# A change to a kernel

A Trainium2 kernel in raw Bass. Each change is traced through the code before it is run; then its result is given, and at the end why.

## The inputs

From the reference program:

~~~python
kernel_name = 'mk_conv_attn_hybrid_d2_conv_nhwc128_8b78d5'
~~~

The reference program's inputs, by name, type and shape:

~~~text
x: float32 [4, 32, 128, 128]
L0_conv_key_w: float32 [1, 16, 16, 9, 2]
L0_conv_key_skip_w: float32 [1, 16]
L0_conv_key_skip_b: float32 [16]
L0_conv_query_w: float32 [1, 16, 16, 9, 2]
L0_conv_query_skip_w: float32 [1, 16]
L0_conv_query_skip_b: float32 [16]
L0_conv_value_w: float32 [1, 16, 16, 9, 2]
L0_conv_value_skip_w: float32 [1, 16]
L0_conv_value_skip_b: float32 [16]
L0_conv_proj_w: float32 [16, 1, 32, 17, 2]
L0_conv_proj_skip_w: float32 [16, 1]
L0_conv_proj_skip_b: float32 [1]
L0_conv_norm1_g: float32 [1]
L0_conv_norm1_b: float32 [1]
L0_conv_attn_norm_g: float32 [1]
L0_conv_attn_norm_b: float32 [1]
L0_conv_norm2_g: float32 [1]
L0_conv_norm2_b: float32 [1]
L0_conv_mixer_w1: float32 [1, 1, 32, 17, 2]
L0_conv_mixer_skip_w1: float32 [1, 1]
L0_conv_mixer_skip_b1: float32 [1]
L0_conv_mixer_norm_g1: float32 [1]
L0_conv_mixer_norm_b1: float32 [1]
L0_conv_mixer_w2: float32 [1, 1, 32, 17, 2]
L0_conv_mixer_skip_w2: float32 [1, 1]
L0_conv_mixer_skip_b2: float32 [1]
L0_conv_mixer_norm_g2: float32 [1]
L0_conv_mixer_norm_b2: float32 [1]
L0_conv_mixer_out_g: float32 [1]
L0_conv_mixer_out_b: float32 [1]
L1_attn_rotation_params: float32 [16384]
L1_attn_entangle_params: float32 [16384]
L1_attn_Wq: float32 [128, 128]
L1_attn_Wk: float32 [128, 128]
L1_attn_Wv: float32 [128, 128]
L1_ffn_router_w: float32 [128, 8]
L1_ffn_router_b: float32 [8]
L1_ffn_expert_w: float32 [8, 128, 128]
L1_ffn_expert_b: float32 [8, 128]
~~~

## The kernel

This version passes the check below. Parts that the changes do not touch are left out, as marked.

~~~python
from contextlib import ExitStack
import numpy as np
import concourse.bass as bass
from concourse import mybir
F32 = mybir.dt.float32
F32R = mybir.dt.float32r
F16 = mybir.dt.float16
ALU = mybir.AluOpType
ACT = mybir.ActivationFunctionType
AX = mybir.AxisListType
P = 128
NB, NT, NH, NW = 4, 32, 128, 128
# ... lines 13 to 55 left out
    low = np.zeros((ROWS, K17))
# ... lines 57 to 59 left out
    low[0, 0] = 1
# ... lines 61 to 103 left out
        self.before, self.per = self.n, per
# ... lines 105 to 119 left out
def memory(nc, ctx, where):
# ... lines 121 to 149 left out
        m.rows, m.cols, m.batch, m.low, m.var = tab('rows', FM), tab('cols', FM), tab('batch'), tab('low'), tab('var')
# ... lines 151 to 276 left out
    with ExitStack() as l2:
        m.lnH = sb(l2, "normed_high", [P, RING, GRP, P], F16)
        m.lnL = sb(l2, "normed_low", [P, RING, GRP, P], F16)
        m.ln = sb(l2, "normed", [P, 4, GRP, D])
# ... lines 281 to 291 left out
def stage_tokens(nc, held, m, ins, const):
    s = semaphores(nc, held, "tokens", "dft tables x0 x1 x2 x3 weights cleared scalars v sums averaged added rooted split "
                                       "first copied spread picked fixed high low second evicted wready wturned wcopied")
# ... lines 295 to 312 left out
    with nc.Block() as block:
# ... lines 314 to 341 left out
        def _(act):
# ... lines 343 to 386 left out
            for lo, hi in chunks:
# ... lines 388 to 391 left out
                e.then_inc(s.high, 1)
# ... lines 393 to 447 left out
        def _(vec):
# ... lines 449 to 488 left out
            def low(i):
                lo, hi = chunks[i]
                vec.wait_ge(s.high, i + 1)
                for b in range(NB):
                    t = slice(NT * b, NT * b + NT)
                    e = vec.scalar_tensor_tensor(out=m.h33L[:, t, lo:hi], in0=m.half33[:, t, lo:hi], scalar=m.col[:, 16 + b:17 + b],
                                                 in1=m.h33H[:, t, lo:hi], op0=ALU.mult, op1=ALU.subtract)
                e.then_inc(s.low, 1)
# ... lines 497 to 551 left out
def stage_modes(nc, held, m):
    s = semaphores(nc, held, "modes", "v modes weights high turned copied gram upper lower spread")
# ... lines 554 to 558 left out
    with nc.Block() as block:
        @block.vector
        def _(vec):
# ... lines 562 to 583 left out
            vec.drain().then_inc(s.high, 1)
# ... lines 585 to 664 left out
        def _(pe):
            pe.wait_ge(s.high, 1)
# ... lines 667 to 942 left out
def stage_inverse(nc, held, m, kind, mix=None, ins=None):
    s = semaphores(nc, held, "inverse_" + kind, "in0 in1 in2 in3 v sized rooted total scaled turned high low first bhigh "
# ... lines 945 to 1002 left out
    with nc.Block() as block:
# ... lines 1004 to 1042 left out
        def _(pe):
            def first(q):
                if q == 0:
                    pe.wait_ge(s.high, len(COEF_BANKS))
# ... lines 1047 to 1079 left out
            for r, xs in enumerate(COEF_BANKS):
                if r >= 6:
                    pe.wait_ge(s.high, r - 5)
# ... lines 1083 to 1099 left out
        def _(act):
# ... lines 1101 to 1126 left out
            for r, xs in enumerate(COEF_BANKS):
                act.wait_ge(s.turned, r + 1)
                n = len(xs)
                act.activation(m.coefH[:, :, xs[0]:xs[0] + n], turned(r), ACT.Copy, scale=up[0:FM] if kind == 'proj' else 1.0).then_inc(s.high, 1)
# ... lines 1131 to 1155 left out
        def _(vec):
# ... lines 1157 to 1219 left out
            for r, xs in enumerate(COEF_BANKS):
                vec.wait_ge(s.high, r + 1)
                n = len(xs)
                dst, high = (t[:, :, xs[0]:xs[0] + n] for t in (m.coefL, m.coefH))
                vec.scalar_tensor_tensor(out=dst, in0=turned(r), scalar=up[0:FM] if kind == 'proj' else 1.0, in1=high,
# ... lines 1225 to 1570 left out
def turn_at(n, low):
    return {2: 2 + 2 * low, 3: 10 + low, 4: 21 + low}.get(n, (n - 4) * KT + 14 + 2 * low)
def norm_at(n, i):
    return {1: i // 2 - 1, 2: 6 + i, 3: 14 + i, 4: 24 + i}.get(n, (n - 4) * KT + 18 + 2 * i)
def norms_at(n):
    return {1: 1, 2: 12, 3: 20, 4: 30}.get(n, (n - 4) * KT + 28)
# ... lines 1577 to 1595 left out
def stage_attention(nc, held, m, ins, f):
    s = semaphores(nc, held, "attn", "scored inner outer high low valued left_a left_b split prepared pool_v turned "
# ... lines 1598 to 1617 left out
    with nc.Block() as block:
        @block.tensor
        def _(pe):
# ... lines 1621 to 1636 left out
            def values(t):
                c, k = divmod(t, KT)
                par = c // QN % 2
                pe.wait_ge(s.high, t + 1)
# ... lines 1641 to 1705 left out
            def turn_next(t):
                pe.wait_ge(f.normed, t + 1)
# ... lines 1708 to 1770 left out
        def _(act):
# ... lines 1772 to 1783 left out
            def normed_next(t):
# ... lines 1785 to 1788 left out
                e.then_inc(f.normed, 1)
            def high_next(t):
                act.wait_ge(f.turned, t + 1)
                act.copy(m.lnH[:, t], banked(m, t % 2)).then_inc(f.high, 1)
# ... lines 1793 to 1832 left out
        def _(vec):
# ... lines 1834 to 1936 left out
            def low_next(t):
                vec.wait_ge(f.high, t + 1)
# ... lines 1939 to 1958 left out
            for t in range(STEPS):
# ... lines 1960 to 1963 left out
                vec.tensor_copy(m.wH[:, t % DEEP, :], m.wt[:, t % 2, :]).then_inc(s.high, 1)
                if k == LEAD - 2 and c:
                    leave(c - 1)
                vec.wait_ge(s.high, t + 1)
# ... lines 1968 to 2031 left out
            for _ in row_variance(vec, chain, m, LAST, f.factor):
                pass
            steps = gate_algebra(vec, chain, m, f, 0, [0])
            next(steps)
            vec.wait_ge(f.rooted, 2)
            row_shift(vec, chain, m, LAST, f.factor)
            for _ in steps:
                pass
        @block.gpsimd
        def _(pool):
            done = 0
            def after(e):
                nonlocal done
                done += 1
                e.then_inc(s.pool_v, 1)
                pool.wait_ge(s.pool_v, done)
            def prepare(n, i):
                if n >= 2 * QN and i == 0:
                    pool.wait_ge(s.valued, KT * QN * (n // QN - 1))
                par, g = n // QN % 2, i // 4
                img, tile = n * PERQ + 4 * g, n % QN * PERQ + 4 * g
                cols = slice(0, D - 1)
                x, t = m.b[:, img:img + 4, cols], m.centred[:, g, :, cols]
                high, low = m.vH[:, par, tile:tile + 4, cols], m.vL[:, par, tile:tile + 4, cols]
                if i % 4 == 0:
                    after(pool.tensor_tensor(t, x, over(m.fk[:, 0, img:img + 4], 2, D - 1), ALU.subtract))
                elif i % 4 == 1:
                    after(pool.tensor_tensor(t, t, over(m.fk[:, 1, img:img + 4], 2, D - 1), ALU.mult))
                elif i % 4 == 2:
                    after(pool.tensor_copy(high, t))
                else:
                    pool.tensor_tensor(low, t, high, ALU.subtract).then_inc(s.prepared, 1)
                    pool.wait_ge(s.prepared, 2 * n + g if n else 1)
            def split(c, i):
                h, part = i // 2, slice(i // 2 * 512, i // 2 * 512 + 512)
                if i == 0 and c:
                    _, filled, _, u = side(('result', c - 1, 2))
                    pool.wait_ge(filled, u + 1)
                if i % 2 == 0:
                    pool.wait_ge((s.left_a, s.left_b)[h], c + 1)
                    after(pool.tensor_copy(m.oH[:, part], m.oS[:, part]))
                else:
                    pool.tensor_tensor(m.oL[:, part], m.oS[:, part], m.oH[:, part], ALU.subtract).then_inc(s.split, 1)
            for i in range(4):
                prepare(0, i)
            pool.wait_ge(s.prepared_v, 1)
            for n in range(1, QN + 1):
                for i in range(8):
                    prepare(n, i)
            pool.memset(m.bias, 0.0).then_inc(f.cleared, 1)
            for c in range(1, CHUNKS):
                for k in range(KT):
                    if c == CHUNKS - 1 and k == 4:
                        pool.wait_ge(s.low, c * KT + k + 1)
                        pool.memset(m.ln[:, :, :, D - 1:D], 1.0).then_inc(f.ones, 1)
                    if k < 4:
                        pool.wait_ge(s.low, c * KT + k + 1)
                        split(c - 1, k)
                    if c + QN < CHUNKS and 4 <= k < 12:
                        pool.wait_ge(s.low, c * KT + k + 1)
                        prepare(c + QN, k - 4)
            for i in range(4):
                split(CHUNKS - 1, i)
        @block.sync
        def _(sp):
            for c in range(CHUNKS):
                sp.wait_ge(s.norms, 2 * c + 2)
                if c >= 2:
                    sp.wait_ge(s.scored, KT * (c - 1))
                for src, dst in ((m.rowH, m.qH), (m.rowL, m.qL)):
                    sp.dma_start(dst[D - 1:D, c % 2, :].rearrange("p (i t) -> p i t", i=PERQ), src[:, c % 4, :])\
                        .then_inc(row[c % 2], 16)
                if c == 2:
                    with nc.allow_non_contiguous_dma(reason="weights of the experts, once"):
                        sp.dma_start(m.w8[:, 0:EC].rearrange("p (e c) -> p e c", e=EXPERTS),
                                     ins['L1_ffn_expert_w'].rearrange("e d c -> d e c")).then_inc(f.loaded, 16)
                        sp.dma_start(m.w8[:, EC:], ins['L1_ffn_router_w']).then_inc(f.loaded, 16)
                        sp.wait_ge(f.cleared, 1)
                        sp.dma_start(m.bias[D - 1:D, 0:EC].rearrange("p (e c) -> p e c", e=EXPERTS),
                                     ins['L1_ffn_expert_b'].unsqueeze(0)).then_inc(f.biased, 16)
# ... lines 2112 to 2117 stand in the diff
    prep, pieces, exps = {}, {}, {}
    for k in range(1, len(BATCHES)):
        at, slots = first[k - 1] * GRP, BATCHES[k - 1] * GRP
        parts = min(7, slots // 5)
        spread = slots - 1 - parts - DELAY - 1
        for i in range(BATCHES[k]):
            prep.setdefault(at + i * spread // BATCHES[k], []).append(first[k] + i)
        for i in range(parts):
            pieces[at + slots - 1 - parts + i] = (k, parts)
        exps[at + slots - parts] = k
    return first, prep, pieces, exps
def gate_algebra(vec, c, m, s, k, first):
    n = BATCHES[k] * GRP
    up, down = m.wsize[:, 4:5], m.wsize[:, 5:6]
    logit, ex, cnt, win = (x[:, 0:n, :] for x in (m.logit, m.ex, m.cnt, m.win))
    gate, top, total = m.gate[:, first[k] * GRP:first[k] * GRP + n, :], m.g1[:, 0, 0:n], m.g1[:, 1, 0:n]
    vec.wait_ge(s.logits, first[k] + BATCHES[k])
    wide = m.ps[6 if k else 2][:, 0:n * 2 * EXPERTS].rearrange("p (t c e) -> p t c e", c=2, e=EXPERTS)
    c.step(vec.tensor_scalar(logit, wide[:, :, 0], down, None, ALU.mult))
    vec.scalar_tensor_tensor(out=logit, in0=wide[:, :, 1], scalar=down, in1=logit, op0=ALU.mult, op1=ALU.add)\
        .then_inc(s.copied, 1)
    vec.wait_ge(s.copied, k + 1)
    c.step(vec.tensor_reduce(top, logit, AX.X, ALU.max))
    vec.tensor_tensor(ex, logit, over(top, 2, EXPERTS), ALU.subtract).then_inc(s.shifted, 1)
    c.step(vec.tensor_copy(cnt, over(m.rank, 1, n)))
    for d in range(1, EXPERTS):
        ahead, later = slice(0, EXPERTS - d), slice(d, EXPERTS)
        c.step(vec.tensor_tensor(win[:, :, ahead], logit[:, :, ahead], logit[:, :, later], ALU.is_ge))
        c.step(vec.tensor_tensor(cnt[:, :, ahead], cnt[:, :, ahead], win[:, :, ahead], ALU.subtract))
        c.step(vec.tensor_tensor(cnt[:, :, later], cnt[:, :, later], win[:, :, ahead], ALU.add))
        yield
    vec.wait_ge(s.exp, k + 1)
    c.step(vec.scalar_tensor_tensor(out=gate, in0=cnt, scalar=1.5, in1=ex, op0=ALU.is_lt, op1=ALU.mult))
    c.step(vec.tensor_reduce(total, gate, AX.X, ALU.add))
    c.step(vec.tensor_scalar(total, total, up, None, ALU.mult))
    c.step(vec.reciprocal(total, total))
    vec.tensor_tensor(gate, gate, over(total, 2, EXPERTS), ALU.mult).then_inc(s.gates, 1)
    yield
def ffn_semaphores(nc, held):
    return semaphores(nc, held, "ffn", "loaded cleared biased v factor rooted weights ones normed turned high low logits "
                      "shifted exp copied gates squared floored tile_d tile_a chain scaled halved paired result "
                      "stored0 stored1")
def stage_ffn(nc, held, m, out, s):
    out_img = out.rearrange("b t h w -> h (b t) w")
    stored = [s.stored0, s.stored1]
    first, prep, pieces, exps = batch_plan()
    batch_of = [k for k, n in enumerate(BATCHES) for _ in range(n)]
    DBANK, ABANK = [2, 3, 7], [4, 5]
    order = []
    for n in range(NI + 1):
        order += [(n, 0), (n - 1, 2), (n, 1), (n - 1, 3)]
    order = [(n, e) for n, e in order if 0 <= n < NI]
    place = {key: i for i, key in enumerate(order)}
    with nc.Block() as block:
        @block.sync
        def _(sp):
            for g in range(NG):
                sp.wait_ge(s.result, (g + 1) * GRP)
                sp.dma_start(out_img[:, g * GRP:g * GRP + GRP, :], m.y[:, g % 2]).then_inc(stored[g % 2], 16)
            for u in (0, 1):
                sp.wait_ge(stored[u], NG // 2 * 16)
        @block.tensor
        def _(pe):
            def turn(t):
                pe.wait_ge(s.normed, t + 1)
                reached(pe, s.low, t - 1)
                for j in range(GRP):
                    mm = pe.transpose(m.ps[t % 2][:, j * P:j * P + P], m.ln[:, t % 4, j, :], m.ident)
                mm.then_inc(s.turned, 1)
            def logit(t):
                k = batch_of[t]
                pe.wait_ge(s.low, t + 1)
                if t == first[k]:
                    reached(pe, s.copied, k)
                for j in range(GRP):
                    at = ((t - first[k]) * GRP + j) * 2 * EXPERTS
                    part, cols = m.ps[6][:, at:at + 2 * EXPERTS], slice(EXPERTS * D, EXPERTS * D + 2 * EXPERTS)
                    pe.matmul(part, m.lnH[:, t % RING, j, :], m.w8H[:, cols], start=True, stop=False)
                    mm = pe.matmul(part[:, 0:EXPERTS], m.lnL[:, t % RING, j, :], m.w8H[:, cols][:, 0:EXPERTS],
                                   start=False, stop=True)
                mm.then_inc(s.logits, 1)
            def expert(n):
                t, j = divmod(n, GRP)
                pe.wait_ge(s.low, t + 1)
                for h, bank in ((0, m.ps[DBANK[n % 3]]), (1, m.ps[ABANK[n % 2]])):
                    if h == 0 and n >= 3:
                        pe.wait_ge(s.chain, place[n - 3, 3] + 1)
                    if h == 1 and n >= 2:
                        pe.wait_ge(s.scaled, n - 1)
                    cols = slice(512 * h, 512 * h + 512)
                    pe.matmul(bank, m.lnH[:, t % RING, j, :], m.w8H[:, cols], start=True, stop=False)
                    pe.matmul(bank, m.lnH[:, t % RING, j, :], m.w8L[:, cols], start=False, stop=False)
                    pe.matmul(bank, m.lnL[:, t % RING, j, :], m.w8H[:, cols], start=False, stop=True)\
                        .then_inc((s.tile_d, s.tile_a)[h], 1)
            for n in range(NI):
                expert(n)
                for t in prep.get(n - DELAY, []):
                    logit(t)
                for t in prep.get(n - 2, []):
                    turn(t)
        @block.scalar
        def _(act):
            def normed(t, tiles):
                reached(act, s.turned, t - 3)
                for j in tiles:
                    img = t * GRP + j
                    e = act.activation(m.ln[:, t % 4, j, 0:D - 1], m.b[:, img, 0:D - 1], ACT.Identity,
                                       scale=m.fac[:, 1, img:img + 1], bias=m.fac[:, 2, img:img + 1])
                if tiles[-1] == GRP - 1:
                    e.then_inc(s.normed, 1)
            def high(t):
                act.wait_ge(s.turned, t + 1)
                if t >= RING:
                    act.wait_ge(s.tile_a, (t - RING + 1) * GRP)
                act.copy(m.lnH[:, t % RING], banked(m, t % 2)).then_inc(s.high, 1)
            def exps_of(k):
                act.wait_ge(s.shifted, k + 1)
                part = m.ex[:, 0:BATCHES[k] * GRP, :]
                act.activation(part, part, ACT.Exp).then_inc(s.exp, 1)
            def scaled(n):
                act.wait_ge(s.tile_a, n + 1)
                act.wait_ge(s.gates, batch_of[n // GRP] + 1)
                if n >= 3:
                    act.wait_ge(s.halved, n - 2)
                for e in range(4):
                    o = act.activation(m.pb[:, n % 3, e, :], m.ps[ABANK[n % 2]][:, e * D:e * D + D], ACT.Copy,
                                       scale=m.gate[:, n, 4 + e:5 + e])
                o.then_inc(s.scaled, 1)
            for n in range(NI):
                scaled(n)
# ... lines 2248 to 2256 stand in the diff
        def _(vec):
            c = Chain(vec, s.v)
            def low(t):
                vec.wait_ge(s.high, t + 1)
                vec.tensor_tensor(m.lnL[:, t % RING], banked(m, t % 2), m.lnH[:, t % RING], ALU.subtract).then_inc(s.low, 1)
            def add(n, e):
                if not 0 <= n < NI:
                    return
                if e == 0:
                    vec.wait_ge(s.tile_d, n + 1)
                    vec.wait_ge(s.gates, batch_of[n // GRP] + 1)
                    if n >= 4:
                        vec.wait_ge(s.result, n - 3)
                    acc = m.b[:, n, :]
                else:
                    vec.wait_ge(s.chain, place[n, e - 1] + 1)
                    acc = m.u[:, n % 4, :]
                vec.scalar_tensor_tensor(out=m.u[:, n % 4, :], in0=m.ps[DBANK[n % 3]][:, e * D:e * D + D],
                                         scalar=m.gate[:, n, e:e + 1], in1=acc, op0=ALU.mult, op1=ALU.add)\
                    .then_inc(s.chain, 1)
            work = None
            for n in range(NI + 1):
                if n in pieces:
                    k, parts = pieces[n]
                    work = work or gate_algebra(vec, c, m, s, k, first)
                    for _ in range(-(-8 // parts)):
                        next(work, None)
                    if n + 1 not in pieces:
                        for _ in work:
                            pass
# ... lines 2287 to 2296 stand in the diff
                if n < NI:
                    pool.wait_ge(s.scaled, n + 1)
                    if n >= 2:
                        pool.wait_ge(s.paired, n - 1)
                    pool.tensor_tensor(m.half[:, n % 2], m.pb[:, n % 3, 0:2], m.pb[:, n % 3, 2:4], ALU.add).then_inc(s.halved, 1)
                if 0 <= n - 1 < NI:
                    v = n - 1
                    pool.wait_ge(s.halved, v + 1)
                    if v >= 2:
                        pool.wait_ge(s.result, v - 1)
                    pool.tensor_tensor(m.one[:, v % 2], m.half[:, v % 2, 0], m.half[:, v % 2, 1], ALU.add).then_inc(s.paired, 1)
                if 0 <= n - 2 < NI:
                    v = n - 2
                    g, j = divmod(v, GRP)
                    pool.wait_ge(s.paired, v + 1)
                    pool.wait_ge(s.chain, place[v, 3] + 1)
                    if j == 0 and g >= 2:
                        pool.wait_ge(stored[g % 2], g // 2 * 16)
                    pool.tensor_tensor(m.y[:, g % 2, j, :], m.one[:, v % 2], m.u[:, v % 4, :], ALU.add).then_inc(s.result, 1)
def build(nc, ins, const, where, out, upto=99):
    with ExitStack() as ctx:
        mix = nc.dram_tensor("mixed_scratch", (NI, NH, NW), F32, kind="Internal").ap()
        m = memory(nc, ctx, where)
        held, ffn = [], []
        stages = [
            lambda: stage_tokens(nc, held, m, ins, const),
            lambda: stage_modes(nc, held, m),
            lambda: stage_scores(nc, held, m),
            lambda: stage_mix(nc, held, m, mix),
            lambda: stage_inverse(nc, held, m, 'proj', mix=mix, ins=ins),
            lambda: stage_factors(nc, held, m),
            lambda: stage_inverse(nc, held, m, 'mix1', ins=ins),
            lambda: stage_mixer(nc, held, m),
            lambda: stage_inverse(nc, held, m, 'mix2'),
            lambda: stage_maps(nc, held, m, ins),
            lambda: stage_attention(nc, held, m, ins, ffn[0]),
            lambda: stage_ffn(nc, held, m, out, ffn[0]),
        ]
        for i, stage in enumerate(stages[:upto]):
            if i == 6:
                nc.clear_and_free_semaphores(held)
                held.clear()
                nc.all_engine_barrier()
                ffn.append(ffn_semaphores(nc, held))
            stage()
NAMES = ['x'] + SCALARS + [
    'L0_conv_key_w', 'L0_conv_key_skip_w', 'L0_conv_key_skip_b', 'L0_conv_query_w', 'L0_conv_query_skip_w',
    'L0_conv_query_skip_b', 'L0_conv_value_w', 'L0_conv_value_skip_w', 'L0_conv_value_skip_b', 'L0_conv_proj_w',
    'L0_conv_proj_skip_w', 'L0_conv_mixer_w1', 'L0_conv_mixer_w2', 'L1_attn_rotation_params',
    'L1_attn_entangle_params', 'L1_attn_Wq', 'L1_attn_Wk', 'L1_attn_Wv', 'L1_ffn_router_w', 'L1_ffn_router_b',
    'L1_ffn_expert_w', 'L1_ffn_expert_b']
def kernel(**inputs):
    import concourse.bacc as bacc
    from concourse.bass_utils import run_bass_kernel_spmd
    nc = bacc.Bacc("TRN2", target_bir_lowering=False, num_devices=1)
    arrays, ins = {}, {}
    for name in NAMES:
        a = np.ascontiguousarray(inputs[name])
        arrays[f"in_{name}"] = a
        ins[name] = nc.dram_tensor(f"in_{name}", a.shape, mybir.dt.from_np(a.dtype), kind="ExternalInput").ap()
    table, where = tables()
    arrays["tables"] = table
    const = nc.dram_tensor("tables", table.shape, F32, kind="ExternalInput").ap()
    out = nc.dram_tensor("result", inputs['x'].shape, F32, kind="ExternalOutput").ap()
    build(nc, ins, const, where, out)
    got = run_bass_kernel_spmd(nc, [arrays], core_ids=[0])
    return got.results[0]["result"]
~~~

## The check

Each version is built for the chip and then run in the instruction-level simulator with its race detector on. The run must end, and the outputs must be finite and agree with the reference within bounds. A version can fail by a data race, a semaphore race, a deadlock, NaN or inf, wrong values, a read of memory that it has not written, or a refusal by the build. The simulator fills memory that was never written with NaN and refuses most reads of bytes that still belong to an earlier tile.

## Change 1, to the kernel above

~~~diff
--- before.py
+++ after.py
@@ -2112,6 +2112,7 @@
                         sp.dma_start(m.bias[D - 1:D, EC:], ins['L1_ffn_router_b'].unsqueeze(0)).then_inc(f.biased, 16)
 BATCHES = [3, 5, 8, 8, 8]
 RING = 16
+SPARSE = 3
 DELAY = 5
 def batch_plan():
     first = [sum(BATCHES[:k]) for k in range(len(BATCHES))]
@@ -2248,9 +2249,13 @@
                 for t in prep.get(n - 1, []):
                     normed(t, (2, 3))
                 for t in prep.get(n - 2, []):
-                    high(t)
+                    if batch_of[t] < SPARSE:
+                        high(t)
                 for t in prep.get(n, []):
                     normed(t, (0, 1))
+                for t in prep.get(n - 2, []):
+                    if batch_of[t] >= SPARSE:
+                        high(t)
                 if n in exps:
                     exps_of(exps[n])
         @block.vector
@@ -2287,10 +2292,14 @@
                         work = None
                 add(n, 0)
                 add(n - 1, 2)
+                for t in prep.get(n - 4, []):
+                    if batch_of[t] >= SPARSE:
+                        low(t)
                 add(n, 1)
                 add(n - 1, 3)
                 for t in prep.get(n - 3, []):
-                    low(t)
+                    if batch_of[t] < SPARSE:
+                        low(t)
         @block.gpsimd
         def _(pool):
             for n in range(NI + 2):
~~~

### Trace

1. The diff, hunk by hunk.
 - Hunk 1 adds `SPARSE = 3`, a Python constant.
 - Hunk 2 (scalar queue): for batches 3 and 4, `high(t)` moves behind `normed(t, (0, 1))` in the same trip. It touches `m.lnH`, PSUM banks `t % 2`, `s.turned`, `s.tile_a`, `s.high`; the neighbours touch `m.ln` and `s.normed`.
 - Hunk 3 (vector queue): for batches 3 and 4, `low(t)` moves from the end of trip p+3 to the middle of trip p+4, where p is the key of t in `prep`. It touches `m.lnL`, `m.lnH`, banks `t % 2`, `s.high`, `s.low`; the neighbours are the `add` calls.

2. The schedule by hand. `first` = [0, 3, 8, 16, 24].
 - k=1: spread 3, t=3..7 at p = 0, 0, 1, 1, 2.
 - k=2: at 12, spread 9, t=8..15 at p = 12..19.
 - k=3: at 32, parts 6, spread 19, t=16..23 at p = 32, 34, 36, 39, 41, 43, 46, 48; pieces 57..62, `exps[58]`.
 - k=4: the same plus 32, t=24..31 at p = 64, 66, 68, 71, 73, 75, 78, 80; pieces 89..94, `exps[90]`.

 `SPARSE = 3` thus selects exactly t=16..31.

3. Is any `high` or `low` dropped, doubled or out of order? The two filters `< SPARSE` and `>= SPARSE` are complementary in each pair of loops. Old lows end at vector trip 19+3 = 22, and new ones run from 32+4 = 36 to 80+4 = 84, inside `range(NI + 1)`. Highs run at 34..82, inside `range(NI)`. Within batches 3 and 4 every p has one tile and p rises, so the counts of `s.high` and `s.low` still mean tile t at value t+1. Each semaphore gains in this stage from one engine only.

4. Scalar queue, first changed trip with both neighbours: n=34. Now `normed(17, (0, 1))` comes first, then `high(16)`. Could normed stall on something that high would have released? It waits through `reached(act, s.turned, t - 3)`, with t=17 giving 14. The body of `reached` is left out; by its use it waits for that count. Turn 13 sits at PE trip 17+2 = 19, long before. For t=18 at n=36 the need is 15, turn 14 at PE trip 20. For t=20 at n=41, 17 is needed: turn 16 at PE trip 34, requiring no high after 16. In general normed(t) needs turn(t-4), whose p is at least 9 smaller inside batch 3 or 4, so nothing circular appears.

5. Does the swap affect `m.ln`? Normed(17) writes `m.ln[:, 1]`, read by turn(13), closed by that `s.turned` wait. `high` reads PSUM and writes `m.lnH`, so the exchanged instructions share no bytes. The `s.normed` increment comes with tiles (2, 3) at p+1, and both halves stay in queue order.

6. Slot reuse in `m.lnH`. `high(16)` writes slot 0 and waits `s.tile_a` ≥ (16-16+1)*4 = 4, the last expert of tile 0. That increment is on the third matmul of h=1, after all reads of tile 0 by logit and expert on PE. The Trainium skill's TensorE page says matmuls start and end in program order. `high(31)` waits 64, given by expert(63), while scalar trip 82 already passed `scaled(82)`, which waits 83.

7. Slot reuse in `m.lnL`. `low(t)` waits `s.high` ≥ t+1, and high(t) itself came after that `s.tile_a` wait. So reads of tile t-16 precede the write transitively; moving low later keeps this.

8. PSUM banks 0 and 1, now held longer. turn(t) has `reached(pe, s.low, t - 1)`, so low(t-2) has finished before the same bank is overwritten. high(t) waits `s.turned` t+1, low(t) waits high(t). PE, scalar and vector accesses to one bank thus form a chain with no overlap. While low(t) reads bank t%2, turn(t+1) may write the other bank, and the adds read banks 2, 3, 7. No collision.

9. Does the later low starve turn? Turn(t) is at PE trip p(t)+2 and needs low(t-2) at vector trip p(t-2)+4. The smallest gap p(t)-p(t-2) is 4 (32 to 36, 39 to 43 being 4 as well). Then low(t-2) is at vector trip p(t) at the latest, which needs only expert(p(t)) through `s.tile_d`, issued two trips before. For t=16 and 17 the need is low(14) and low(15), at trips 21 and 22.

10. Does the later low starve logit? Logit(t) is at PE trip p+5 and waits low t+1 at vector trip p+4. Tight case: PE trip 41 runs expert(41), logit(18), turn(19). Low(18) is in vector trip 40 behind `add(40, 0)` and `add(39, 2)`. These want `s.tile_d` ≥ 41 from expert(40), `s.result` ≥ 37, and chain values of earlier adds. Result 37 needs image 36: `scaled(36)`, the pool sums, and `add(36, 3)` at vector trip 37. None lies behind PE trip 41. Low(18) also needs high(18) at scalar trip 38, which needs turn(18) at PE trip 38. The chain descends in trip number, so it ends.

11. Scalar side of that cycle: `high(19)` at trip 41 waits for turn(19), which sits behind logit(18). Logit(18) needs scalar only up to trip 38, plus scaled values below 41. Expert(41) h=1 wants `s.scaled` ≥ 40, from scaled(39). Closed.

12. Last trip: low(31) at vector 84, logit(31) at PE 85, pieces start at 89 with `vec.wait_ge(s.logits, first[k] + BATCHES[k])` = 32. For batch 3: low(23) at 52, logit(23) at 53, piece at 57. Both arrive ahead. Experts of tile 16 begin at 64, of tile 24 at 96, and find `s.low` long satisfied.

13. Low's new neighbours on the vector queue. It stands between `add(n - 1, 2)` and `add(n, 1)`. `add(n, 1)` waits `s.chain` ≥ `place[n, 0] + 1`, and `add(n - 1, 3)` waits its own predecessor, so the read-after-write on `m.u` still has explicit waits. Add order is (n,0), (n-1,2), (n,1), (n-1,3), the same as `order`, so `place` stays right; low increments `s.low`, never `s.chain`.

14. Legality: the moved instructions keep their operands; low has one PSUM input and one SBUF input, so the single-PSUM-input limit of the Trainium skill's PSUM page holds. `batch_of` and `SPARSE` are visible in the nested functions. No memory is added.

15. Weighing: no fault was met. The riskiest access is the delayed read of bank `t % 2` by low against the next transpose there, closed by `reached(pe, s.low, t - 1)`; the tightest liveness point is logit(18) at PE trip 41, fed by vector trip 40. The arithmetic is unchanged, so the forecast is a pass.

Verdict before the run: it passes the check (chance of passing: 96 in 100).

### Result

The version passed the check.

## Why change 1 passed

A near version deadlocked:

~~~text
DeadlockException: Deadlock detected!
simulate(): machine quiescent with 15 timeline(s) still parked — deadlock:
  Core 0: PE waits for DVE, DVE waits for PE.
  Core 0: PE is stuck at I-23154 (Matmult, kernel.py:2185): ffn_low (Sem111) is 3 and must be >= 4. DVE I-25885 (TensorTensor, kernel.py:2261) would add 1, but comes 3 instructions after I-25880, where DVE is stuck; 28 more instructions would add to it.
  Core 0: DVE is stuck at I-25880 (EventSemaphore, just before kernel.py:2274): ffn_tile_d (Sem119) is 4 and must be >= 5. PE I-23168 (Matmult, kernel.py:2210) would add 1, but comes 12 instructions after I-23154, where PE is stuck; 123 more instructions would add to it.
[cut]
~~~

From that version to this one:

~~~diff
--- before.py
+++ after.py
@@ -2113,4 +2113,5 @@
 BATCHES = [3, 5, 8, 8, 8]
 RING = 16
+SPARSE = 3
 DELAY = 5
 def batch_plan():
@@ -2248,8 +2249,12 @@
                 for t in prep.get(n - 1, []):
                     normed(t, (2, 3))
+                for t in prep.get(n - 2, []):
+                    if batch_of[t] < SPARSE:
+                        high(t)
                 for t in prep.get(n, []):
                     normed(t, (0, 1))
                 for t in prep.get(n - 2, []):
-                    high(t)
+                    if batch_of[t] >= SPARSE:
+                        high(t)
                 if n in exps:
                     exps_of(exps[n])
@@ -2289,7 +2294,11 @@
                 add(n - 1, 2)
                 for t in prep.get(n - 4, []):
-                    low(t)
+                    if batch_of[t] >= SPARSE:
+                        low(t)
                 add(n, 1)
                 add(n - 1, 3)
+                for t in prep.get(n - 3, []):
+                    if batch_of[t] < SPARSE:
+                        low(t)
         @block.gpsimd
         def _(pool):
~~~

The place most easily broken is the low copy of the tiles whose preparation is dense. Batch 1 has p = 0, 0, 1, 1, 2 for t = 3..7. At PE trip 3, `turn(5)` runs `reached(pe, s.low, t - 1)`, so `s.low` must be 4, which `low(3)` gives.

In the near version every `low` sat under `prep.get(n - 4, [])`. `low(3)` then came in vector trip 4, behind `add(4, 0)`, whose `vec.wait_ge(s.tile_d, n + 1)` asks for 5. Only `expert(4)` at PE trip 4 gives that, and it comes after `turn(5)`. The message shows this cycle: PE stuck with ffn_low at 3 and 4 wanted, DVE stuck with ffn_tile_d at 4 and 5 wanted.

Here `if batch_of[t] < SPARSE` under `prep.get(n - 3, [])` keeps `low(3)` in vector trip 3, after `add(2, 3)`. That trip needs nothing later than `expert(3)`, which precedes `turn(5)`.

The later place serves only t = 16..31, where p(t) - p(t-2) is at least 4. `turn(t)` at PE trip p(t)+2 needs a low from vector trip p(t) at the latest. The deciding rule is the one the message shows: an engine's queue stops at its first unmet wait.

On a chip. No chip run of this version is shown, and a pass in the simulator leaves that open.

The trace in hindsight. Steps 9 and 10 decided it: they set the trip of each moved `low` against the `turn` and `logit` that wait for it, which is the near version's failure mechanism. Step 3 noted that the earlier batches keep their place.

Step 15 is false in "the tightest liveness point is logit(18) at PE trip 41". That point has one trip of slack, as vector trip 40 feeds PE trip 41. `turn(5)` at PE trip 3 needs `low(3)` at vector trip 3, with no slack, and `turn(7)` needs `low(5)`, both at trip 4.

Step 4 rested on the left-out body of `reached`; the near version's message supports its reading as a wait for that count. The result settles the liveness doubts of steps 4 and 9 to 12 in the simulator.

To carry over. When a producer moves one trip later in a software pipeline, compare its trip with the consumer's for the densest spacing of tiles as well as the sparse one, and list which waits stand before it on its own queue.
